# A change to a kernel

A Trainium2 kernel in raw Bass. Each change is traced through the code before it is run; then its result is given, and at the end why.

## The inputs

From the reference program:

~~~python
kernel_name = 'mk_prb_d4_jaxref_r8_b8c64a'
~~~

The reference program's inputs, by name, type and shape:

~~~text
L0_attn_x: float32 [16, 256, 128]
L0_attn_norm_weight: float32 [128]
L0_attn_Wk: float32 [64, 128]
L0_attn_Wv: float32 [128, 128]
L0_attn_Wq: float32 [64, 128]
L0_attn_eta: float32 [64]
L0_attn_Wout: float32 [128, 128]
L0_ffn_W1: float32 [512, 128]
L0_ffn_b1: float32 [512]
L0_ffn_W2: float32 [128, 512]
L0_ffn_b2: float32 [128]
L1_attn_norm_g: float32 [128]
L1_attn_norm_b: float32 [128]
L1_attn_qw: float32 [128, 128]
L1_attn_kw: float32 [128, 128]
L1_attn_vw: float32 [128, 128]
L1_attn_ow: float32 [128, 128]
L1_attn_ob: float32 [128]
L1_attn_ffn_norm_g: float32 [128]
L1_attn_ffn_norm_b: float32 [128]
L1_attn_w1: float32 [256, 128]
L1_attn_b1: float32 [256]
L1_attn_w2: float32 [128, 256]
L1_attn_b2: float32 [128]
L1_ffn_gate_w: float32 [128, 4]
L1_ffn_gate_b: float32 [4]
L1_ffn_dp_w1: float32 [128, 64]
L1_ffn_dp_b1: float32 [64]
L1_ffn_dp_w2: float32 [64, 1]
L1_ffn_dp_b2: float32 [1]
L1_ffn_ew1: float32 [4, 128, 256]
L1_ffn_eb1: float32 [4, 256]
L1_ffn_ew2: float32 [4, 256, 128]
L1_ffn_eb2: float32 [4, 128]
L2_attn_mem_W: float32 [128, 128]
L2_attn_mem_b: float32 [128]
L2_attn_P: float32 [10, 128]
L2_attn_Wi: float32 [128, 128]
L2_attn_bi: float32 [128]
L2_attn_Wl1: float32 [128, 128]
L2_attn_bl1: float32 [128]
L2_attn_Wl2: float32 [128, 128]
L2_attn_bl2: float32 [128]
L2_attn_Wo: float32 [128, 128]
L2_attn_bo: float32 [128]
L2_attn_fgate: float32 [1]
L2_attn_lrate: float32 [1]
L2_attn_Wg: float32 [128, 256]
L2_attn_bg: float32 [128]
L2_attn_W1: float32 [512, 128]
L2_attn_b1: float32 [512]
L2_attn_W2: float32 [128, 512]
L2_attn_b2: float32 [128]
L2_attn_g1: float32 [128]
L2_attn_be1: float32 [128]
L2_attn_g2: float32 [128]
L2_attn_be2: float32 [128]
L2_attn_g3: float32 [128]
L2_attn_be3: float32 [128]
L2_ffn_gate: float32 [128, 8]
L2_ffn_W1: float32 [8, 128, 512]
L2_ffn_b1: float32 [8, 512]
L2_ffn_W2: float32 [8, 512, 128]
L2_ffn_b2: float32 [8, 128]
L2_ffn_Ws1: float32 [128, 512]
L2_ffn_bs1: float32 [512]
L2_ffn_Ws2: float32 [512, 128]
L2_ffn_bs2: float32 [128]
L3_attn_w_qkv: float32 [384, 128]
L3_attn_b_qkv: float32 [384]
L3_attn_w_out: float32 [128, 128]
L3_attn_b_out: float32 [128]
L3_ffn_w1: float32 [8, 128, 512]
L3_ffn_b1: float32 [8, 512]
L3_ffn_w2: float32 [8, 512, 128]
L3_ffn_b2: float32 [8, 128]
L3_ffn_gate_w: float32 [128, 8]
L3_ffn_gate_b: float32 [8]
~~~

## The kernel

This version passes the check below. Parts that the changes do not touch are left out, as marked.

~~~python
from contextlib import ExitStack
import numpy as np
import concourse.bass as bass
from concourse import mybir
ALU = mybir.AluOpType
ACT = mybir.ActivationFunctionType
F32 = mybir.dt.float32
I32 = mybir.dt.int32
BF16 = mybir.dt.bfloat16
AX = mybir.AxisListType.X
T = 4096
NB, S = 16, 256
TW = 512
NT = T // TW
C = 8
NC = S // C
EARLY = [
    ("wk", 128), ("wq", 128), ("wv", 128), ("wout", 128), ("f1", 512), ("f2", 512),
    ("q1", 128), ("k1", 128), ("v1", 128), ("o1", 128), ("w11", 256), ("w12", 256),
    ("gw1", 4), ("dw1", 64), ("dw2", 1),
]
WEIGHTS = [
# ... lines 23 to 26 left out
BIASES = [
# ... lines 28 to 35 left out
CONSTS = [
# ... lines 37 to 41 left out
ECONSTS = [("sel", 1024), ("dq", 256), ("dk", 256)]
def offsets(table):
    at, n = {}, 0
    for name, w in table:
        at[name] = (n, w)
        n += w
    return at, n
WAT, NW = offsets(WEIGHTS)
EAT, NE = offsets(EARLY + ECONSTS)
BAT, NBI = offsets(BIASES)
CAT, NCO = offsets(CONSTS)
def constants():
# ... lines 54 to 82 left out
    c["desc"] = np.tile(8.0 - np.arange(8), (128, 1))
    c["par"] = (p[:, None] // 64 == (p[None, :] // C) % 2)
    c["i40"] = np.tile(np.arange(40)[None, :], (128, 1))
    c["pcol"] = p[:, None]
    c["colr"] = np.tile(np.concatenate([(p // 8) % 4 == r for r in range(4)])[None, :], (128, 1))
    c["colr"] = np.tile(c["colr"], 1)
    return {n: np.asarray(a, np.float32) for n, a in c.items()}
class Eng:
    def __init__(self, sem):
        self.sem, self.n, self.items = sem, 0, []
    def __call__(self, fn, *waits):
        self.items.append((fn, flat(waits), True))
        self.n += 1
        return (self.sem, self.n)
    def chain(self, fn, *waits):
        return self(fn, (self.sem, self.n), *waits)
    def last(self):
        return (self.sem, self.n)
    def dma(self, fn, tok, *waits):
        self.items.append((lambda e: fn(e).then_inc(tok[0], 16), flat(waits), False))
    def play(self, eng):
        seen = {}
        for fn, waits, counted in self.items:
            for sem, v in waits:
                if v > seen.get(id(sem), 0):
                    eng.wait_ge(sem, v)
                    seen[id(sem)] = v
            r = fn(eng)
            if counted:
                r.then_inc(self.sem, 1)
def flat(waits):
    out = []
    for w in waits:
        if isinstance(w, list):
            out += flat(w)
        elif w is not None:
            out.append(w)
    return out
class Ring:
    def __init__(self, ids):
        self.idle = [(k, []) for k in ids]
        self.n = len(self.idle)
    def get(self):
        return self.idle.pop(0)
    def free(self, k, *toks):
        self.idle.append((k, list(toks)))
    def reset(self):
        assert len(self.idle) == self.n
        self.idle = [(k, []) for k, _ in sorted(self.idle)]
def pipe(gens, depth):
    gens = iter(gens)
    live = []
    while True:
        if len(live) < depth:
            g = next(gens, None)
            if g is not None:
                live.append(g)
        if not live:
            return
        for g in list(live):
            if next(g, 1) is not None:
                live.remove(g)
def program(nc, xT, early, wts, bia, con, m1, m2, m3, outT):
    with ExitStack() as ctx:
        def sb(name, shape, dt=F32):
            return ctx.enter_context(nc.sbuf_tensor(name, shape, dt))
        def sem(name):
            return ctx.enter_context(nc.semaphore(name))
        A, V, G, P, SP = (Eng(sem("s_" + n)) for n in ("act", "dve", "pool", "pe", "sp"))
        BIG = [sb(f"big{i}", [128, T]) for i in range(8)]
        WT = sb("wt", [128, NW])
        BI = sb("bi", [128, NBI])
        CO = sb("co", [128, NCO])
        MW = sb("mw", [128, 8192])
        TMP = sb("tmp", [128, 9, TW])
        SM = sb("sm", [128, 1100])
        PS = ctx.enter_context(nc.psum_tensor("ps", [128, 8, 512], F32))
        def W(n, a=0, b=None):
            if n in EAT:
                o, w = EAT[n]
                return MW[:, 2048 + o + a:2048 + o + (w if b is None else b)]
            o, w = WAT[n]
            return WT[:, o + a:o + (w if b is None else b)]
        def B(n, a=0, b=None):
            o, w = BAT[n]
            return BI[:, o + a:o + (w if b is None else b)]
        def K(n, a=0, b=None):
            if n in EAT:
                return W(n, a, b)
            o, w = CAT[n]
            return CO[:, o + a:o + (w if b is None else b)]
        smat = [0]
        def small(n):
            a = smat[0]
            smat[0] += n
            assert smat[0] <= 1100
            return SM[:, a:a + n]
        PB = Ring(range(8))
        TB = Ring(range(9))
        RST = small(32)
        RR = Ring(range(8))
        def mm(out, lhsT, rhs, start=True, stop=True):
            return lambda e: e.matmul(out, lhsT, rhs, start=start, stop=stop)
        def mms(*fs):
            def go(e):
                for f in fs:
                    r = f(e)
                return r
            return go
        def act(out, in_, f, scale=1.0, bias=None, **kw):
            if f == ACT.Copy:
                return lambda e: e.activation(out, in_, f, scale=scale, **kw)
            return lambda e: e.activation(out, in_, f, bias=K("zero")[0:out.shape[0], :] if bias is None else bias,
                                          scale=scale, **kw)
        def tt(out, a, b, op):
            return lambda e: e.tensor_tensor(out, a, b, op)
        def ts(out, a, s1, s2, op0, op1=None):
            if op1 is None:
                return lambda e: e.tensor_scalar(out, a, s1, None, op0)
            return lambda e: e.tensor_scalar(out, a, s1, s2, op0, op1)
        def stt(out, a, s, b, op0, op1):
            return lambda e: e.scalar_tensor_tensor(out=out, in0=a, scalar=s, in1=b, op0=op0, op1=op1)
        def ttr(out, a, b, acc):
            return lambda e: e.tensor_tensor_reduce(out, a, b, 1.0, 0.0, ALU.mult, ALU.add, acc)
        def red(out, a, op=ALU.add):
            return lambda e: e.tensor_reduce(out, a, AX, op)
        def rcp(out, a):
            return lambda e: e.reciprocal(out, a)
        def tr(out, a):
            n = a.shape[0]
            return lambda e: e.transpose(out, a, K("ident")[0:n, 0:n])
        def cp(out, a):
            return lambda e: e.tensor_copy(out, a)
        MU, AD, SU, MX, MN = ALU.mult, ALU.add, ALU.subtract, ALU.max, ALU.min
        def bar():
            toks = [e.last() for e in (A, V, G, P)]
            for e in (A, V, G, P):
                e.items.append((lambda eng: None, toks, False))
            for r in (PB, TB, RR):
                r.reset()
            return toks
        def sl(t):
            return slice(t * TW, (t + 1) * TW)
        s_x, s_w, s_c, s_m1, s_m2, s_m3 = (sem(n) for n in ("d_x", "d_w", "d_c", "d_m1", "d_m2", "d_m3"))
        X = BIG[1]
# ... lines 228 to 235 left out
        def rstd_gen(sq, k, eps, mean, res, floor=None, n=TW):
# ... lines 237 to 254 left out
            res.append((b, p))
        def ln_gen(src, dst, t, eps=None, gb=None, rms=False, wait=()):
            s = sl(t)
            if not rms:
                b, w = PB.get()
                p = P(mm(PS[:, b, :], K("mean"), src[:, s]), w, *wait)
                yield
                v = V(tt(dst[:, s], src[:, s], PS[:, b, :], SU), p)
# ... lines 263 to 279 left out
            if gb is not None and len(gb) == 2:
                yield
                A(act(dst[:, s], dst[:, s], ACT.Identity, bias=gb[1]), v)
        def lin_gen(t, dst, w, src, f, bias=None, scale=1.0):
            b, wt = PB.get()
            p = P(mm(PS[:, b, :], w, src[:, sl(t)]), wt)
            yield
            a = A(act(dst[:, sl(t)], PS[:, b, :], f, bias=bias, scale=scale), p)
            PB.free(b, a)
        def ffn_gen(t, src, w1, b1, nh, func, w2, fin):
            bo, wo = PB.get()
            hs = []
# ... lines 292 to 310 left out
        pipe((ln_gen(X, XN, t) for t in range(NT)), 4)
        bar()
        pipe((ln_gen(XN, XR, t, eps=K("eps6"), gb=[B("nw")], rms=True) for t in range(NT)), 4)
# ... lines 314 to 332 left out
        pipe([g for t in range(NT) for g in (phi_gen(t, KB, W("wk"), EK), phi_gen(t, Q, W("wq")),
                                              lin_gen(t, VT, W("wv"), XR, ACT.Copy))], 4)
        qs = small(8)
# ... lines 336 to 346 left out
        RND = 12582912.0
# ... lines 348 to 354 left out
        def fin0(t):
            def f(b, p):
                V(stt(X[:, sl(t)], PS[:, b, :], B("f2b"), X[:, sl(t)], AD, AD), p)
                return V.chain(tt(X[:, sl(t)], X[:, sl(t)], XN[:, sl(t)], AD))
            return f
        pipe((ffn_gen(t, XN, lambda j: W("f1", 128 * j, 128 * j + 128), lambda j: B("f1b", j, j + 1), 4, ACT.Relu,
                      lambda j: W("f2", 128 * j, 128 * j + 128), fin0(t)) for t in range(NT)), 2)
        bar()
        def cv(buf, c, r=slice(0, 128)):
            return buf[r, 128 * c:128 * c + 128]
        U = BIG[7]
        Mst = U[:, 0:1024].rearrange("p (a d) -> p a d", a=8)
        Mun = U[:, 1024:2048].rearrange("p (a d) -> p a d", a=8)
        EKBL = U[:, 2048:3072].rearrange("p (a h f) -> p a h f", a=8, h=2)
        RT = [U[:, 3072:3776].rearrange("p (j x) -> p j x", j=8), TMP[:, 0:2, :].rearrange("p a n -> p (a n)")[:, 0:704]
              .rearrange("p (j x) -> p j x", j=8)]
        EXP = TMP[:, 2:4, :].rearrange("p a n -> p (a n)")[:, 0:704].rearrange("p (j x) -> p j x", j=8)
# ... lines 372 to 377 left out
        SC = [TMP[:, 6 + i, :] for i in range(2)]
# ... lines 379 to 381 left out
        KEM = [XN[:, 256 * i:256 * i + 256].rearrange("p (k n) -> p k n", k=2) for i in range(2)]
        def sv(i):
            o = SC[i]
            return dict(ek=o[:, 0:64], kap=o[:, 64:65], eb=o[:, 65:66], vs=o[:, 66:67], c=o[:, 67:68],
                        G=o[:, 68:92], e1=o[:, 92:172], rep=o[:, 172:252], B=o[:, 252:260], F=o[:, 260:268],
                        x=o[:, 268:356], t8=o[:, 356:364], kapn=o[:, 364:365], nB=o[:, 365:373],
                        K3=o[:, 373:400], C2=o[:, 400:424], d8=o[:, 424:432], u8=o[:, 432:440])
        st = small(64)
# ... lines 390 to 412 left out
        def outer(a, n, b, m):
            return (a.rearrange("p (x y) -> p x y", y=1).broadcast_to((128, n, m)),
                    b.rearrange("p (x y) -> p x y", x=1).broadcast_to((128, n, m)))
# ... lines 416 to 518 left out
        for _ in prep(0):
# ... lines 520 to 522 left out
        P_, q_ = Pst, qst
# ... lines 524 to 662 left out
        pipe((mo_gen(b_) for b_ in range(NB)), 4)
        bar()
        X = BIG[0]
        XG, XA, QF, KF, YF = BIG[2], BIG[3], BIG[4], BIG[5], BIG[6]
        XN = BIG[1]
        pipe((ln_gen(X, XN, t) for t in range(NT)), 4)
# ... lines 669 to 673 left out
        gsc = small(32)
        def group_norm(src, dst, g_, b_):
            for n in range(NB):
                V.chain(lambda e, n=n: e.bn_stats(bst, src[:, n * S:(n + 1) * S]))
# ... lines 678 to 715 left out
        pipe([g for t in range(NT) for g in (qk_gen(t, W("q1"), QF, "dq"), qk_gen(t, W("k1"), KF, "dk"))], 3)
        bar()
        AB = BIG[7]
        KM = [AB[:, 1024 * i:1024 * i + 1024].rearrange("p (r n) -> p r n", r=4) for i in range(2)]
        VM = [AB[:, 2048 + 1024 * i:3072 + 1024 * i].rearrange("p (a r n) -> p a r n", a=2, r=4) for i in range(2)]
        KT_ = [BIG[6][:, 256 * i:256 * i + 256].rearrange("p (a n) -> p a n", a=2) for i in range(2)]
        VTK = [BIG[6][:, 512 + 256 * i:768 + 256 * i].rearrange("p (a n) -> p a n", a=2) for i in range(2)]
        SBD = [BIG[6][:, 1024 + 128 * i:1152 + 128 * i] for i in range(2)]
        YT = [BIG[6][:, 1280 + 256 * i:1536 + 256 * i] for i in range(2)]
        S1 = [BIG[6][:, 1792 + 1024 * i:2816 + 1024 * i].rearrange("p (a r n) -> p a r n", a=2, r=4) for i in range(2)]
        setfree = [[], []]
# ... lines 727 to 789 left out
        pipe((ret_gen(n) for n in range(NB)), 2)
        bar()
        group_norm(XA, XG, B("fg1"), B("fb1"))
        def fin1(t):
            def f(b, p):
                v = V(stt(X[:, sl(t)], PS[:, b, :], B("b12"), X[:, sl(t)], AD, AD), p)
                return V.chain(tt(X[:, sl(t)], X[:, sl(t)], XA[:, sl(t)], AD))
            return f
# ... lines 798 to 800 left out
        R = [BIG[7][:, 256 * i:256 * i + 256] for i in range(8)]
        def r3(ap, n):
            return ap[:, 0:32 * n].rearrange("p (b e) -> p b e", e=n)
        def bc(ap, n):
            return ap.rearrange("p (b e) -> p b e", e=1).broadcast_to((128, 32, n))
        def logits(wt, n, bias, dst):
            p = P(mms(*[mm(PS[:, 0, n * k:n * k + n], XN[:, 128 * k:128 * k + 128], wt) for k in range(32)]))
            if bias is None:
                V.chain(cp(dst[:, 0:32 * n], PS[:, 0, 0:32 * n]), p)
            else:
                V.chain(tt(r3(dst, n), r3(PS[:, 0, :], n),
                           bias.rearrange("p (b e) -> p b e", b=1).broadcast_to((128, 32, n)), AD), p)
        def softmax8(lg, n, tmp):
            m, z = small(32), small(32)
            V.chain(red(m, r3(lg, n), MX))
            V.chain(tt(r3(lg, n), r3(lg, n), bc(m, n), SU))
            a = A(act(lg[:, 0:32 * n], lg[:, 0:32 * n], ACT.Exp), V.last())
            V.chain(red(z, r3(lg, n)), a)
            V.chain(rcp(z, z))
            V.chain(tt(r3(lg, n), r3(lg, n), bc(z, n), MU))
        def moe(n, nh, w1, b1, func, w2, b2, wtok, waits):
            def gen(t, e_):
                b, w = PB.get()
# ... lines 824 to 829 left out
                PB.free(b, a0)
                def fin(bo, p):
                    v = V(stt(TMP[:, kb, :], PS[:, bo, :], b2(e_), TMP[:, kb, :], AD, MU), p, a0)
                    v2 = V.chain(tt(X[:, sl(t)], X[:, sl(t)], TMP[:, kb, :], AD))
                    TB.free(kb, v2)
                    return v
# ... lines 836 to 890 left out
        pipe((ln_gen(X, XN, t) for t in range(NT)), 4)
# ... lines 892 to 894 left out
        def xt_gen(k, dst):
            b, w = PB.get()
            p = P(mms(*[tr(PS[:, b, 128 * j:128 * j + 128], XN[:, 128 * (k + j):128 * (k + j) + 128])
                        for j in range(4)]), w)
            yield
            a = A(act(dst[:, 128 * k:128 * k + 512], PS[:, b, :], ACT.Copy), p)
            PB.free(b, a)
        pipe((xt_gen(4 * k, XT) for k in range(8)), 2)
        bar()
        d_idx = nc.dram_tensor("d_idx", (4096,), mybir.dt.uint32).ap()
        d_xt = nc.dram_tensor("d_xt", (4096, 136), F32).ap()
        d_acc = nc.dram_tensor("d_acc", (4096, 128), F32).ap()
        d_xs = nc.dram_tensor("d_xs", (5120, 128), F32).ap()
        d_ys = nc.dram_tensor("d_ys", (5120, 128), F32).ap()
# ... lines 909 to 913 left out
        IX = small(32).bitcast(mybir.dt.uint32)
        def views(a, n, b, m):
            return (a[:, 0:n].rearrange("p (x y) -> p x y", y=1).broadcast_to((128, n, m)),
                    b.rearrange("p (x y) -> p x y", x=1).broadcast_to((128, n, m)))
# ... lines 918 to 922 left out
        V.chain(lambda e: e.memset(thr, 0.0))
        def b32(ap):
            return ap.rearrange("p (b e) -> p b e", b=1).broadcast_to((128, 32, 8))
        for bit in range(29, -1, -1):
# ... lines 927 to 934 left out
        def prefix(m, out, tmp):
            p = P(mms(mm(PS[:, 0, 0:256], K("lt"), m), mm(PS[:, 0, 256:512], K("one"), m)), V.last())
            V.chain(cp(tmp, PS[:, 0, 256:512]), p)
            x, y = tmp, out
            for sh in (1, 2, 4, 8, 16):
                V.chain(cp(y[:, 0:8 * sh], x[:, 0:8 * sh]))
                V.chain(tt(y[:, 8 * sh:256], x[:, 8 * sh:256], x[:, 0:256 - 8 * sh], AD))
                x, y = y, x
            V.chain(tt(x, x, PS[:, 0, 256:512], SU))
            V.chain(tt(out, x, PS[:, 0, 0:256], AD))
# ... lines 945 to 961 left out
        OH = BIG[4][:, :].bitcast(BF16).rearrange("p (x n) -> p x n", n=32)
        OL = BIG[5][:, :].bitcast(BF16).rearrange("p (x v n) -> p x v n", v=2, n=16)
        V.chain(tt(OH, *views(ph, 256, K("i40", 0, 32), 32), ALU.is_equal))
        LO = BIG[6][:, 0:2048].bitcast(BF16).rearrange("p (x n) -> p x n", n=16)
# ... lines 966 to 975 left out
        IDX = BIG[6][:, 2048:2048 + 32].bitcast(mybir.dt.uint32).rearrange("p (h l) -> p h l", h=2)
# ... lines 977 to 1006 left out
        def gx(e_):
            return BIG[3][:, 544 * e_:544 * e_ + 544] if e_ < 7 else BIG[7][:, 0:544]
        def experts2():
            YO = [BIG[5][:, 512 * i:512 * i + 512] for i in range(8)]
            def gen(e_):
# ... lines 1012 to 1035 left out
                kk, aa = hs[3]
                p = P(mm(PS[:, bo, :], MW[:, 4096 + 512 * e_ + 384:4096 + 512 * e_ + 512], TMP[:, kk, :],
                         start=False, stop=True), aa)
                TB.free(kk, p)
                yield
                k, w = TB.get()
                a = A(act(TMP[:, k, :], PS[:, bo, :], ACT.Identity, bias=B("m2b2", e_, e_ + 1)), p, w)
                yield
                p = P(mms(*[tr(PS[:, bo, 128 * q:128 * q + 128], TMP[:, k, 128 * q:128 * q + 128]) for q in range(4)]), a)
                TB.free(k, p)
                yield
                for q in range(4):
                    v = V(ts(YO[e_][:, 128 * q:128 * q + 128], PS[:, bo, 128 * q:128 * q + 128],
                             gx(e_)[:, 136 * q + 128 + e_:136 * q + 129 + e_], None, MU), p)
                PB.free(bo, v)
                before = (s_s[e_ - 1], 64) if e_ else (s_z, 64)
                for q in range(4):
                    c = 4 * e_ + q
                    src = YO[e_][:, 128 * q:128 * q + 128]
                    G.dma(lambda e, src=src, c=c: e.indirect_dma_start(
                        d_acc, bass.IndirectOffsetOnAxis(ap=IX[:, c:c + 1], axis=0), src, None, compute_op=AD),
                        (s_s[e_], 0), v, before)
            pipe((gen(e_) for e_ in range(8)), 2)
            s_a = sem("d_a")
            SP.dma(lambda e: e.dma_start(BIG[6][:, :].rearrange("p (b d) -> p b d", b=32),
                                         d_acc.rearrange("(b p) d -> p b d", p=128)), (s_a, 16), (s_s[7], 64), bar())
            for k in range(8):
                b, w = PB.get()
                p = P(mms(*[tr(PS[:, b, 128 * q:128 * q + 128], BIG[6][:, 512 * k + 128 * q:512 * k + 128 * q + 128])
                            for q in range(4)]), w, (s_a, 16))
                v = V(tt(X[:, 512 * k:512 * k + 512], X[:, 512 * k:512 * k + 512], PS[:, b, :], AD), p)
                PB.free(b, v)
        XP = DG[0:32, 0:2048].rearrange("p (b d) -> p b d", b=16)
        for q_ in range(4):
            b, w = PB.get()
            p = P(mms(*[tr(PS[0:32, b, 128 * j:128 * j + 128],
                           XN[:, 256 * (4 * q_ + j) + 96:256 * (4 * q_ + j) + 128]) for j in range(4)]), w)
            a = A(act(XP[:, 4 * q_:4 * q_ + 4, :], PS[0:32, b, :].rearrange("p (b d) -> p b d", b=4), ACT.Copy), p)
            PB.free(b, a)
        bar()
        wm, wz = small(32), small(32)
        SCL = 128 ** -0.5
        def win_gen(k):
            half = k % 2
            nk = 160 if half else 128
            q0 = 128 * k
            b, w = PB.get()
            p = P(mm(PS[:, b, 0:nk], XN[:, q0:q0 + 128], XN[:, q0 + 128 - nk:q0 + 128]), w)
            yield
            kt, w = TB.get()
            sc_ = TMP[:, kt, 0:nk]
            v = V(stt(sc_, PS[:, b, 0:nk], SCL, K("band") if half else K("band0"), MU, AD), p, w)
            PB.free(b, v)
            v = V.chain(red(wm[:, k:k + 1], sc_, MX))
            v = V.chain(ts(wm[:, k:k + 1], wm[:, k:k + 1], -1.0, None, MU))
            yield
            a = A(act(sc_, sc_, ACT.Exp, bias=wm[:, k:k + 1], accum_out=wz[:, k:k + 1]), v)
            yield
            v = V(rcp(wz[:, k:k + 1], wz[:, k:k + 1]), a)
            v = V.chain(ts(sc_, sc_, wz[:, k:k + 1], None, MU))
            yield
            b, w = PB.get()
            fs = [tr(PS[:, b, 0:128], sc_[:, nk - 128:nk])]
            if half:
                fs.append(tr(PS[0:32, b, 128:256], sc_[:, 0:32]))
            p = P(mms(*fs), v, w)
            yield
            a = A(act(TMP[:, kt, 256:384], PS[:, b, 0:128], ACT.Copy), p)
            if half:
                a = A(act(TMP[0:32, kt, 384:512], PS[0:32, b, 128:256], ACT.Copy), p)
            yield
            fs = [mm(PS[:, b, 256:384], XT3[:, k, :], TMP[:, kt, 256:384], stop=not half)]
            if half:
                fs.append(mm(PS[:, b, 256:384], XP[:, k // 2, :], TMP[0:32, kt, 384:512], start=False))
            p = P(mms(*fs), a)
            TB.free(kt, p)
            yield
            v = V(tt(X1[:, q0:q0 + 128], PS[:, b, 256:384], XN[:, q0:q0 + 128], AD), p)
            PB.free(b, v)
        pipe((win_gen(k) for k in range(32)), 4)
        bar()
        pipe((ln_gen(X1, X1, t, gb=[B("g21"), B("be21")]) for t in range(NT)), 4)
        bar()
        def kn_gen(src, dst, n0, n):
            k, w = TB.get()
            a = A(act(TMP[:, k, 0:n], src[:, n0:n0 + n], ACT.Square), w)
            yield
            res = []
            yield from rstd_gen(a, k, None, False, res, 1e-12, n)
            b, p = res[0]
            v = V(tt(dst[:, n0:n0 + n], src[:, n0:n0 + n], PS[:, b, 0:n], MU), p)
            PB.free(b, v)
        pk = small(50)
# ... lines 1129 to 1131 left out
        bim = small(1)
        V(tt(bim, B("memb"), B("bi"), SU))
        bar()
        DF = DG
        def mem_gen(kn, kp, h1, h2, df, n0, n):
            s = slice(n0, n0 + n)
            b, w = PB.get()
            p = P(mm(PS[:, b, 0:n], W("wi"), kn[:, s]), w)
            yield
            k, w = TB.get()
            a = A(act(TMP[:, k, 0:n], PS[:, b, 0:n], ACT.Identity, bias=B("bi")), p, w)
            PB.free(b, a)
            yield
            b, w = PB.get()
            p = P(mm(PS[:, b, 0:n], W("wl1"), TMP[:, k, 0:n]), a, w)
            yield
            k2, w = TB.get()
            a = A(act(TMP[:, k2, 0:n], PS[:, b, 0:n], ACT.Silu, bias=B("bl1")), p, w)
            PB.free(b, a)
            yield
            b, w = PB.get()
            p = P(mm(PS[:, b, 0:n], W("wl2"), TMP[:, k2, 0:n]), a, w)
            TB.free(k2, p)
            yield
            a = A(act(h2[:, s], PS[:, b, 0:n], ACT.Silu, bias=B("bl2")), p)
            PB.free(b, a)
            yield
            b, w = PB.get()
            p = P(mm(PS[:, b, 0:n], W("memT"), h2[:, s]), a, w)
            yield
            v = V(stt(df[:, s], PS[:, b, 0:n], B("memb"), TMP[:, k, 0:n], AD, SU), p)
            PB.free(b, v)
            TB.free(k, v)
# ... lines 1165 to 1169 left out
        PB = Ring(range(7))
        def gr_gen(k, n, h2, df):
            s = slice(128 * k, 128 * k + n)
            b, w = PB.get()
            p = P(mms(tr(PS[0:n, b, 0:128], h2[:, s]),
                      tr(PS[0:n, b, 128:256], df[:, s])), w)
            yield
            kt, w = TB.get()
            a = A(act(TMP[0:n, kt, 0:256], PS[0:n, b, 0:256], ACT.Copy), p, w)
            PB.free(b, a)
            yield
            last = n != 128
            p = P(mm(PS[:, 7, 0:128], TMP[0:n, kt, 0:128], TMP[0:n, kt, 128:256], start=(k == 0 and not last), stop=last), a)
            TB.free(kt, p)
        pipe([gr_gen(k, 128, H2, DF) for k in range(32)] + [gr_gen(0, 10, ph2, pdf)], 3)
        wnew = TMP[:, 8, 0:128]
# ... lines 1186 to 1192 left out
        PB = Ring(range(8))
        TB = Ring(range(8))
        MO = KN
        def mo2_gen(t):
# ... lines 1197 to 1200 left out
            k, w = TB.get()
            a = A(act(TMP[:, k, :], PS[:, b, :], ACT.Identity, bias=B("memb")), p, w)
            PB.free(b, a)
            yield
            b, w = PB.get()
            p = P(mm(PS[:, b, :], W("wo2"), TMP[:, k, :]), a, w)
            yield
            a = A(act(MO[:, s], PS[:, b, :], ACT.Identity, bias=B("bo2")), p)
            PB.free(b, a)
            yield
# ... lines 1211 to 1213 left out
            yield
            a = A(act(TMP[:, k, :], PS[:, b, :], ACT.Sigmoid, bias=B("bg")), p)
            PB.free(b, a)
            yield
            v = V(tt(DG[:, s], X1[:, s], MO[:, s], SU), a)
            v = V.chain(tt(DG[:, s], DG[:, s], TMP[:, k, :], MU))
            TB.free(k, v)
# ... lines 1221 to 1223 left out
        pipe((mo2_gen(t) for t in range(NT)), 3)
        bar()
        TB = Ring(range(9))
        X2 = DG
        pipe((ln_gen(DG, X2, t, gb=[B("g22"), B("be22")]) for t in range(NT)), 4)
        bar()
        def fin2(t):
            def f(b, p):
                return V(stt(H1[:, sl(t)], PS[:, b, :], B("b22"), X2[:, sl(t)], AD, AD), p)
            return f
# ... lines 1234 to 1236 left out
        pipe((ln_gen(H1, H1, t, gb=[B("g23"), B("be23")]) for t in range(NT)), 4)
        bar()
        fetch2()
        def fin2s(t):
            def f(b, p):
                v = V(stt(X[:, sl(t)], PS[:, b, :], B("bs2"), X[:, sl(t)], AD, AD), p)
                return V.chain(tt(X[:, sl(t)], X[:, sl(t)], H1[:, sl(t)], AD))
            return f
# ... lines 1245 to 1248 left out
        mw_free = bar()
        SP.dma(lambda e: e.dma_start(MW[:, :], m3), (s_m3, 16), mw_free, (s_m2, 16))
        pipe((ln_gen(X, XN, t) for t in range(NT)), 4)
        bar()
        XU = BIG[5]
# ... lines 1254 to 1259 left out
        p3 = r3(R[0], 8)
        V.chain(red(m, p3, MX))
        V.chain(tt(p3, p3, bc(m, 8), ALU.is_equal))
        V.chain(tt(p3, p3, K("desc").rearrange("p (b e) -> p b e", b=1).broadcast_to((128, 32, 8)), MU))
        V.chain(red(m, p3, MX))
        V.chain(tt(p3, p3, bc(m, 8), ALU.is_equal))
        SCR = BIG[7][:, 3072:4096]
# ... lines 1267 to 1269 left out
        EXI, IXP = SCR[:, 600:640].bitcast(I32), IX
        V.chain(red(cnt, R[0].rearrange("p (b e) -> p e b", e=8)))
        p = P(mm(PS[:, 1, 0:8], K("one"), cnt), V.last())
        V.chain(ts(e1, PS[:, 1, 0:8], 127.0, None, AD), p)
        V.chain(cp(nt.bitcast(I32), e1))
        V.chain(ts(e1.bitcast(I32), nt.bitcast(I32), 7, None, ALU.arith_shift_right))
        V.chain(cp(nt, e1.bitcast(I32)))
        V.chain(cp(e1, nt))
        x, y = e1, e2
        for sh in (1, 2, 4):
            V.chain(cp(y[:, 0:sh], x[:, 0:sh]))
            V.chain(tt(y[:, sh:8], x[:, sh:8], x[:, 0:8 - sh], AD))
            x, y = y, x
        pre, tot = R[1], R[2]
        prefix(R[0], pre, tot)
        V.chain(tt(y, x, nt, SU))
        V.chain(ts(y, y, 128.0, None, MU))
        V.chain(tt(r3(pre, 8), r3(pre, 8), b32(y), AD))
        V.chain(tt(pre, pre, R[0], MU))
        V.chain(red(m, r3(pre, 8)))
        vix = V.chain(cp(IXP, m))
        for k in range(32):
            G.dma(lambda e, k=k: e.indirect_dma_start(
                d_xs, bass.IndirectOffsetOnAxis(ap=IXP[:, k:k + 1], axis=0), XU3[:, k, :], None),
                (s_sx, 0), vix, A.last(), (s_zx, 80))
        V.chain(tt(oh, *views(K("i40"), 40, x, 8), ALU.is_ge))
        V.chain(red(expf, oh))
        V.chain(ts(expf, expf, 7.0, None, MN))
        V.chain(cp(EXI, expf))
        V.chain(tt(oh, *views(expf, 40, K("i40", 0, 8), 8), ALU.is_equal))
        V.chain(ts(ohT, expf, K("pcol"), None, ALU.is_equal))
        pr4 = TMP[:, 0:3, :].rearrange("p a n -> p (a n)")[:, 0:1280].rearrange("p (i j e) -> p i j e", j=4, e=8)
        V.chain(tt(pr4, oh.rearrange("p i (j e) -> p i j e", j=1).broadcast_to((128, 40, 4, 8)),
                   B("m3b1").rearrange("p (i e j) -> p i j e", i=1, e=8).broadcast_to((128, 40, 4, 8)), MU))
        V.chain(red(b1t, pr4))
        bar()
        XSA, XSB = BIG[6], BIG[7][:, 2048:3072]
        xs3 = d_xs.rearrange("(i p) d -> p i d", p=128)
        ys3 = d_ys.rearrange("(i p) d -> p i d", p=128)
        def tile(i):
            return XSA[:, 128 * i:128 * i + 128] if i < 32 else XSB[:, 128 * (i - 32):128 * (i - 31)]
        for g_ in range(5):
            sbv = (XSA[:, 1024 * g_:1024 * g_ + 1024] if g_ < 4 else XSB).rearrange("p (i d) -> p i d", i=8)
            SP.dma(lambda e, g_=g_, sbv=sbv: e.dma_start(sbv, xs3[:, 8 * g_:8 * g_ + 8, :]), (s_lx[g_], 16), (s_sx, 512))
        QF, KF, VF, CF = BIG[2], BIG[3], BIG[4], BIG[5]
        pipe([g for t in range(NT) for g in (lin_gen(t, QF, W("qkv", 0, 128), XN, ACT.Identity, bias=B("bqkv", 0, 1)),
                                              lin_gen(t, KF, W("qkv", 128, 256), XN, ACT.Identity, bias=B("bqkv", 1, 2)))], 4)
        VF3 = VF[:, :].rearrange("p (b d) -> p b d", b=32)
        def v3_gen(k):
            b, w = PB.get()
            p = P(mms(*[mm(PS[:, b, 128 * j:128 * j + 128], XN[:, 128 * (k + j):128 * (k + j) + 128], W("qkv", 256, 384))
                        for j in range(4)]), w)
            yield
            v = V(tt(VF3[:, k:k + 4, :], PS[:, b, :].rearrange("p (b d) -> p b d", b=4),
                     B("bv3").rearrange("p (b d) -> p b d", b=1).broadcast_to((128, 4, 128)), AD), p)
            PB.free(b, v)
        pipe((v3_gen(4 * k) for k in range(8)), 2)
        bar()
        def e3_gen(i):
            b, w = PB.get()
            p = P(tr(PS[:, b, 0:128], tile(i)), w, (s_lx[i // 8], 16), (s_m3, 16))
            yield
            k, w = TB.get()
            a = A(act(TMP[:, k, 0:128], PS[:, b, 0:128], ACT.Copy), p, w)
            yield
            def first(e, k=k, b=b):
                x = e.value_load(EXI[0:1, i:i + 1], min_val=0, max_val=7)
                return e.matmul(PS[:, b, :], TMP[:, k, 0:128], MW[:, bass.ds(x * 512, 512)], start=True, stop=True)
            p = P(first, a)
            TB.free(k, p)
            yield
            k, w = TB.get()
            v = V(cp(TMP[:, k, :], PS[:, b, :]), p, w)
            yield
            p = P(mms(*[tr(PS[:, b, 128 * j:128 * j + 128], TMP[:, k, 128 * j:128 * j + 128]) for j in range(4)]), v)
            yield
            for j in range(4):
                if j % 4 == 3:
                    v = V(ts(TMP[:, k, 384:512], PS[:, b, 384:512], b1t[:, i, 3:4], 0.0, AD, MX), p, a)
                else:
                    a = A(act(TMP[:, k, 128 * j:128 * j + 128], PS[:, b, 128 * j:128 * j + 128], ACT.Relu,
                              bias=b1t[:, i, j:j + 1]), p)
            PB.free(b, a, v)
            yield
            b, w = PB.get()
            def second(e, k=k, b=b):
                x = e.value_load(EXI[0:1, i:i + 1], min_val=0, max_val=7)
                e.matmul(PS[:, b, 0:128], ohT[:, i:i + 1].broadcast_to((128, 128)), W("b2r"), start=True, stop=False)
                for j in range(4):
                    r = e.matmul(PS[:, b, 0:128], TMP[:, k, 128 * j:128 * j + 128],
                                 MW[:, bass.ds(x * 512 + (4096 + 128 * j), 128)], start=False, stop=(j == 3))
                return r
            p = P(second, a, v, w)
            TB.free(k, p)
            yield
            v = V(cp(tile(i), PS[:, b, 0:128]), p)
            PB.free(b, v)
            if i % 8 == 7:
                g_ = i // 8
                sbv = (XSA[:, 1024 * g_:1024 * g_ + 1024] if g_ < 4 else XSB).rearrange("p (i d) -> p i d", i=8)
                SP.dma(lambda e: e.dma_start(ys3[:, 8 * g_:8 * g_ + 8, :], sbv), (s_wy, 16 * g_ + 16), v)
        pipe((e3_gen(i) for i in range(40)), 4)
        for e_ in (A, V, G, P):
            e_.items.append((lambda eng: None, [(s_wy, 80)], False))
        bar()
        YG = BIG[1][:, :].rearrange("p (b d) -> p b d", b=32)
        def y3_gather(k):
            G.dma(lambda e: e.indirect_dma_start(
                YG[:, k, :], None, d_ys, bass.IndirectOffsetOnAxis(ap=IXP[:, k:k + 1], axis=0)), (s_gy, 0), (s_wy, 80))
        EN = CF
        esum = small(8)
        def en_gen(t):
            k, w = TB.get()
            a = A(act(TMP[:, k, :], QF[:, sl(t)], ACT.Square), w)
            yield
            b, w = PB.get()
            p = P(mm(PS[:, b, :], K("s8"), TMP[:, k, :]), a, w)
            TB.free(k, p)
            yield
            a = A(act(EN[:, sl(t)], PS[:, b, :], ACT.Sqrt, accum_out=esum[:, t:t + 1]), p)
            PB.free(b, a)
        pipe((en_gen(t) for t in range(NT)), 3)
        bar()
        et = small(2)
        V(red(et[:, 0:1], esum))
        p = P(mm(PS[:, 0, 0:1], K("one"), et[:, 0:1]), V.last())
        V(ts(et[:, 1:2], PS[:, 0, 0:1], 0.1 / (128.0 * T), None, MU), p)
        V.chain(ts(EN[:, :], EN[:, :], et[:, 1:2], None, ALU.is_gt))
        V.chain(tt(KF[:, :], KF[:, :], EN[:, :], MU))
        bar()
        ISQ = float(np.float32(1.0) / np.sqrt(np.float32(8.0)))
        QM = [BIG[6][:, 1024 * i:1024 * i + 1024].rearrange("p (r n) -> p r n", r=4) for i in range(2)]
        VM = [BIG[6][:, 2048 + 1024 * i:3072 + 1024 * i].rearrange("p (a r n) -> p a r n", a=2, r=4) for i in range(2)]
        PP = [BIG[7][:, 512 * i:512 * i + 512].rearrange("p (a n) -> p a n", a=2) for i in range(8)]
        PTT = [BIG[5][:, 512 * i:512 * i + 512].rearrange("p (a n) -> p a n", a=2) for i in range(8)]
        prg = Ring(range(8))
        ptr = Ring(range(8))
        mxr = Ring(range(8))
        mx = small(16)
        ZZ = [small(32) for _ in range(2)]
        setfree = [[], []]
        con_ = {}
        def at_gen(n, h_):
            i = n % 2
            c0 = n * S
            g_, r = h_ // 4, h_ % 4
            r32 = slice(32 * g_, 32 * g_ + 32)
            if h_ == 0:
                w0 = setfree[i]
                vq = [V(ts(QM[i][:, q, :], QF[:, c0:c0 + S], K("rm", q, q + 1), None, MU), w0) for q in range(4)]
                gv = [G(tt(VM[i][:, h], VF3[:, 2 * n + h, :].rearrange("p (r n) -> p r n", r=1).broadcast_to((128, 4, 128)),
                           K("colr").rearrange("p (r n) -> p r n", r=4), MU), w0) for h in range(2)]
                y3_gather(2 * n)
                y3_gather(2 * n + 1)
                con_[n] = (vq, gv, w0) + PB.get()
            vq, gv, w0, bo, wo = con_[n]
            b, w = PB.get()
            p = P(mms(*[mm(PS[:, b, 256 * h:256 * h + 256], QM[i][r32, r, 128 * h:128 * h + 128],
                           KF[r32, c0:c0 + S]) for h in range(2)]), vq, w)
            yield
            m_, wm_ = mxr.get()
            mm_ = mx[:, 2 * m_:2 * m_ + 2]
            v = V(red(mm_, PS[:, b, :].rearrange("p (h n) -> p h n", h=2), MX), p, wm_)
            v = V.chain(ts(mm_, mm_, -ISQ, None, MU))
            yield
            kp, wp = prg.get()
            for h in range(2):
                a = A(act(PP[kp][:, h, :], PS[:, b, 256 * h:256 * h + 256], ACT.Exp, scale=ISQ,
                          bias=mm_[:, h:h + 1], accum_out=ZZ[i][:, 16 * h + h_:16 * h + h_ + 1]), v, wp, w0)
            mxr.free(m_, a)
            PB.free(b, a)
            yield
            b, w = PB.get()
            p = P(mms(*[tr(PS[:, b, 256 * jh + 128 * ih:256 * jh + 128 * ih + 128],
                           PP[kp][:, ih, 128 * jh:128 * jh + 128]) for jh in range(2) for ih in range(2)]), a, w)
            prg.free(kp, p)
            yield
            kt, wt = ptr.get()
            f = PTT[kt]
            if r % 2:
                a2 = A(act(f, PS[:, b, :].rearrange("p (a n) -> p a n", a=2), ACT.Copy), p, wt)
            else:
                a2 = V(cp(f, PS[:, b, :].rearrange("p (a n) -> p a n", a=2)), p, wt)
            PB.free(b, a2)
            yield
            py = P(mms(*[mm(PS[r32, bo, 0:256], VM[i][:, jh, r, r32], PTT[kt][:, jh, :],
                            start=(r == 0 and jh == 0), stop=(r == 3 and jh == 1)) for jh in range(2)]), a2, gv, wo)
            ptr.free(kt, py)
            if h_ < 15:
                return
            yield
            k2, w2 = TB.get()
            v = V(rcp(ZZ[i], ZZ[i]), a)
            v = V.chain(cp(TMP[:, k2, 0:256].rearrange("p (a d) -> p a d", d=8),
                           ZZ[i].rearrange("p (a d) -> p a d", d=1).broadcast_to((128, 32, 8))), w2)
            k, w = TB.get()
            a = A(act(TMP[:, k, 0:256], PS[:, bo, 0:256], ACT.Copy), py, w)
            p = P(mms(*[mm(PS[:, bo, 128 * h:128 * h + 128], TMP[:, k2, 128 * h:128 * h + 128], K("ident"))
                        for h in range(2)]), v, a)
            TB.free(k2, p)
            yield
            v = V(tt(TMP[:, k, 0:256], TMP[:, k, 0:256], PS[:, bo, 0:256], MU), p)
            yield
            p = P(mm(PS[:, bo, 0:256], W("w3o"), TMP[:, k, 0:256]), v)
            TB.free(k, p)
            yield
            v = V(stt(X[:, c0:c0 + S], PS[:, bo, 0:256], B("bo3"), X[:, c0:c0 + S], AD, AD), p)
            PB.free(bo, v)
            setfree[i] = [v, py, p]
        pipe((at_gen(n, h_) for n in range(NB) for h_ in range(16)), 6)
        bar()
        for k in range(8):
            b, w = PB.get()
            p = P(mms(*[tr(PS[:, b, 128 * q:128 * q + 128], YG[:, 4 * k + q, :]) for q in range(4)]), w, (s_gy, 512))
            v = V(tt(X[:, 512 * k:512 * k + 512], X[:, 512 * k:512 * k + 512], PS[:, b, :], AD), p)
            PB.free(b, v)
        done = bar()
        s_o = sem("d_o")
        SP.dma(lambda e: e.dma_start(outT, X[:, :]), (s_o, 16), done)
        SP.items.append((lambda eng: None, [(s_o, 16)], False))
        block = ctx.enter_context(nc.Block())
        @block.sync
        def _(e):
            SP.play(e)
        @block.scalar
        def _(e):
            A.play(e)
        @block.vector
        def _(e):
            V.play(e)
        @block.gpsimd
        def _(e):
            G.play(e)
        @block.tensor
        def _(e):
            P.play(e)
def kernel(**inp):
    import concourse.bacc as bacc
    from concourse.bass_utils import run_bass_kernel_spmd as run
    f = {k: np.asarray(v) for k, v in inp.items()}
    def pad(a):
        out = np.zeros((128, a.shape[1]), np.float32)
        out[:a.shape[0]] = a
        return out
    def blocks(a):
        n = a.shape[0] // 128
        return a.reshape(n, 128, a.shape[1]).transpose(1, 0, 2).reshape(128, -1)
    def col(a):
        return a.reshape(-1, 128).T
    def row(a):
        return np.broadcast_to(a.reshape(1, -1), (128, a.size))
    L0, L1, L2, L3 = "L0_attn_", "L1_attn_", "L2_attn_", "L3_attn_"
    w = dict(
        wk=np.concatenate([f[L0 + "Wk"].T] * 2, 1), wq=np.concatenate([f[L0 + "Wq"].T] * 2, 1), wv=f[L0 + "Wv"].T,
        wout=f[L0 + "Wout"].T, f1=f["L0_ffn_W1"].T, f2=blocks(f["L0_ffn_W2"].T),
        q1=f[L1 + "qw"].T, k1=f[L1 + "kw"].T, v1=f[L1 + "vw"].T, o1=f[L1 + "ow"].T, w11=f[L1 + "w1"].T,
        w12=blocks(f[L1 + "w2"].T), gw1=f["L1_ffn_gate_w"], dw1=f["L1_ffn_dp_w1"], dw2=pad(f["L1_ffn_dp_w2"]),
        wi=f[L2 + "Wi"].T, wl1=f[L2 + "Wl1"].T, wl2=f[L2 + "Wl2"].T, memT=f[L2 + "mem_W"].T, wo2=f[L2 + "Wo"].T,
        wg=blocks(f[L2 + "Wg"].T), w21=f[L2 + "W1"].T, w22=blocks(f[L2 + "W2"].T), gw2=f["L2_ffn_gate"],
        ws1=f["L2_ffn_Ws1"], ws2=blocks(f["L2_ffn_Ws2"]), pT=f[L2 + "P"].T,
        qkv=f[L3 + "w_qkv"].T, w3o=f[L3 + "w_out"].T, gw3=f["L3_ffn_gate_w"],
        b2r=pad(f["L3_ffn_b2"]))
    b = dict(
# ... lines 1533 to 1538 left out
        memb=col(f[L2 + "mem_b"]), bi=col(f[L2 + "bi"]), bl1=col(f[L2 + "bl1"]), bl2=col(f[L2 + "bl2"]),
        bo2=col(f[L2 + "bo"]), fgate=row(f[L2 + "fgate"]), lrate=row(f[L2 + "lrate"]), bg=col(f[L2 + "bg"]),
        b21=col(f[L2 + "b1"]), b22=col(f[L2 + "b2"]), g21=col(f[L2 + "g1"]), be21=col(f[L2 + "be1"]),
        g22=col(f[L2 + "g2"]), be22=col(f[L2 + "be2"]), g23=col(f[L2 + "g3"]), be23=col(f[L2 + "be3"]),
# ... lines 1543 to 1545 left out
        gb3=row(f["L3_ffn_gate_b"]), bv3=row(f[L3 + "b_qkv"][256:384]))
    def moe(w1, w2):
        e = w1.shape[0]
        return np.concatenate([w1.transpose(1, 0, 2).reshape(128, -1),
                               w2.reshape(e, -1, 128, 128).transpose(2, 0, 1, 3).reshape(128, -1)], 1)
    c = constants()
    arrays = {
        "xT": f["L0_attn_x"].reshape(NB, NC, C, 128).transpose(3, 1, 0, 2).reshape(128, T),
        "early": np.concatenate([w[n] for n, _ in EARLY] + [c[n] for n, _ in ECONSTS], 1),
        "wts": np.concatenate([w[n] for n, _ in WEIGHTS], 1),
# ... lines 1556 to 1563 left out
    args = [nc.dram_tensor(k, v.shape, F32, kind="ExternalInput").ap() for k, v in arrays.items()]
    args.append(nc.dram_tensor("outT", (128, T), F32, kind="ExternalOutput").ap())
    program(nc, *args)
    r = run(nc, [arrays], core_ids=[0])
    return np.ascontiguousarray(r.results[0]["outT"].T).reshape(NB, S, 128)
~~~

## The check

Each version is built for the chip and then run in the instruction-level simulator with its race detector on. The run must end, and the outputs must be finite and agree with the reference within bounds. A version can fail by a data race, a semaphore race, a deadlock, NaN or inf, wrong values, a read of memory that it has not written, or a refusal by the build. The simulator fills memory that was never written with NaN and refuses most reads of bytes that still belong to an earlier tile.

## Change 1, to the kernel above

~~~diff
--- before.py
+++ after.py
@@ -1398,85 +1398,143 @@
         V.chain(tt(KF[:, :], KF[:, :], EN[:, :], MU))
         bar()
         ISQ = float(np.float32(1.0) / np.sqrt(np.float32(8.0)))
-        QM = [BIG[6][:, 1024 * i:1024 * i + 1024].rearrange("p (r n) -> p r n", r=4) for i in range(2)]
-        VM = [BIG[6][:, 2048 + 1024 * i:3072 + 1024 * i].rearrange("p (a r n) -> p a r n", a=2, r=4) for i in range(2)]
-        PP = [BIG[7][:, 512 * i:512 * i + 512].rearrange("p (a n) -> p a n", a=2) for i in range(8)]
-        PTT = [BIG[5][:, 512 * i:512 * i + 512].rearrange("p (a n) -> p a n", a=2) for i in range(8)]
-        prg = Ring(range(8))
+        def half(buf, i):
+            return buf[:, 2048 * i:2048 * i + 2048].bitcast(BF16).rearrange("p (h n) -> p h n", h=16)
+        sets = [(half(MW, 0), half(MW, 1)), (half(MW, 2), half(MW, 3)), (half(BIG[5], 0), half(BIG[5], 1))]
+        PTT = [BIG[6][:, 512 * i:512 * i + 512].rearrange("p (a n) -> p a n", a=2) for i in range(8)]
+        AT = BIG[7]
+        PQ = [[AT[:, 768 * i + 384 * j:768 * i + 384 * j + 384].bitcast(BF16).rearrange("p (a n) -> p a n", a=3)
+               for j in range(2)] for i in range(2)]
+        V9 = [AT[:, 1536 + 288 * i:1824 + 288 * i].rearrange("p (a h d) -> p a h d", a=2, d=9) for i in range(2)]
+        RES = AT[:, 2112:2368]
+        M3 = [AT[:, 2368 + 128 * i:2496 + 128 * i].bitcast(BF16) for i in range(2)]
+        MXB = [AT[:, 2624 + 48 * i:2672 + 48 * i].bitcast(BF16).rearrange("p (a k h) -> p a k h", a=2, h=16)
+               for i in range(2)]
+        MX_ = [AT[:, 2720 + 32 * i:2752 + 32 * i].rearrange("p (a h) -> p a h", a=2) for i in range(2)]
+        MXR = AT[:, 2784:2816].rearrange("p (a h) -> p a h", a=2)
+        IDB = AT[:, 2816:2880].bitcast(BF16)
+        ZR = [AT[:, 2880 + 32 * i:2912 + 32 * i].rearrange("p (a h) -> p a h", a=2) for i in range(2)]
+        d_pt = nc.dram_tensor("d_pt", (NB, 2, 3, 128, 256), BF16).ap()
+        d_mr = nc.dram_tensor("d_mr", (NB, 48, 256), BF16).ap()
+        s_pw, s_st, s_mw, s_mr = ([sem(f"d_{n_}{i}") for i in range(2)] for n_ in ("pw", "st", "mw", "mr"))
+        V(cp(IDB, K("ident")))
+        for q_, k_ in sets:
+            V(lambda e, k_=k_: e.memset(k_[32:64], 1.0))
+        for i in range(2):
+            V(lambda e, i=i: e.memset(V9[i], 1.0))
+        bar()
         ptr = Ring(range(8))
-        mxr = Ring(range(8))
-        mx = small(16)
-        ZZ = [small(32) for _ in range(2)]
-        setfree = [[], []]
-        con_ = {}
+        v9free, setdone, maxtok, scored, bld = [[], []], {}, {}, {}, {}
+        QROW = (0, 0, 0, 1, 1, 2)
+        KROW = (0, 1, 2, 0, 1, 0)
+        def build(n):
+            i, st_ = n % 2, sets[n % 3]
+            c0 = n * S
+            k_ = n // 2
+            for j, src in ((0, QF), (1, KF)):
+                x_ = src[:, c0:c0 + S]
+                pq = PQ[i][j]
+                G.chain(cp(pq[:, 0, :], x_), *([(s_pw[i], 32 * k_)] if k_ else []))
+                G.chain(tt(RES, x_, pq[:, 0, :], SU))
+                G.chain(cp(pq[:, 1, :], RES))
+                G.chain(tt(RES, RES, pq[:, 1, :], SU))
+                g = G.chain(cp(pq[:, 2, :], RES))
+                SP.dma(lambda e, j=j, pq=pq: e.dma_start(d_pt[n, j].rearrange("a p n -> p a n"), pq), (s_pw[i], 0), g)
+            for j, rows in ((0, QROW), (1, KROW)):
+                for t, part in enumerate(rows):
+                    SP.dma(lambda e, j=j, t=t, part=part: e.dma_start(
+                        st_[j][8 * t:8 * t + 8], d_pt[n, j, part].rearrange("(h d) n -> d h n", d=8)),
+                        (s_st[i], 0), (s_pw[i], 32 * k_ + 32), setdone.get(n - 3), scored.get(n - 2))
+            bld[n] = (s_st[i], 192 * k_ + 192)
+        def max_gen(n, h_):
+            i = n % 2
+            qs, ks = sets[n % 3]
+            b, w = PB.get()
+            p = P(mms(*[mm(PS[:, b, 256 * a_:256 * a_ + 256], qs[0:48, h_, 128 * a_:128 * a_ + 128], ks[0:48, h_, :])
+                        for a_ in range(2)]), bld[n], w)
+            if h_ == 15:
+                scored[n] = p
+            yield
+            v = V(red(MX_[i][:, :, h_], PS[:, b, :].rearrange("p (h n) -> p h n", h=2), MX), p)
+            PB.free(b, v)
+            if h_ < 15:
+                return
+            yield
+            V.chain(ts(MX_[i], MX_[i], -1.0, None, MU))
+            V.chain(cp(MXB[i][:, :, 0, :], MX_[i]), maxtok.get(n - 2))
+            V.chain(tt(MXR, MX_[i], MXB[i][:, :, 0, :], SU))
+            V.chain(cp(MXB[i][:, :, 1, :], MXR))
+            V.chain(tt(MXR, MXR, MXB[i][:, :, 1, :], SU))
+            v = V.chain(cp(MXB[i][:, :, 2, :], MXR))
+            b, w = PB.get()
+            p = P(mms(*[mm(PS[0:48, b, 128 * a_:128 * a_ + 128], MXB[i][:, a_].rearrange("p k h -> p (k h)"), IDB)
+                        for a_ in range(2)]), v, w)
+            yield
+            k_ = n // 2
+            v = V(cp(M3[i][0:48, :], PS[0:48, b, 0:256]), p, *([(s_mw[i], 16 * k_)] if k_ else []))
+            PB.free(b, v)
+            maxtok[n] = p
+            SP.dma(lambda e: e.dma_start(d_mr[n], M3[i][0:48, :]), (s_mw[i], 0), v)
+            SP.dma(lambda e: e.dma_start(qs[48:51].rearrange("p h n -> p (h n)"),
+                                         d_mr[n].rearrange("(k h) n -> k (h n)", k=3)),
+                   (s_mr[i], 0), (s_mw[i], 16 * k_ + 16), setdone.get(n - 2))
         def at_gen(n, h_):
             i = n % 2
             c0 = n * S
-            g_, r = h_ // 4, h_ % 4
-            r32 = slice(32 * g_, 32 * g_ + 32)
+            qs, ks = sets[n % 3]
             if h_ == 0:
-                w0 = setfree[i]
-                vq = [V(ts(QM[i][:, q, :], QF[:, c0:c0 + S], K("rm", q, q + 1), None, MU), w0) for q in range(4)]
-                gv = [G(tt(VM[i][:, h], VF3[:, 2 * n + h, :].rearrange("p (r n) -> p r n", r=1).broadcast_to((128, 4, 128)),
-                           K("colr").rearrange("p (r n) -> p r n", r=4), MU), w0) for h in range(2)]
+                if n + 2 < NB:
+                    build(n + 2)
                 y3_gather(2 * n)
                 y3_gather(2 * n + 1)
-                con_[n] = (vq, gv, w0) + PB.get()
-            vq, gv, w0, bo, wo = con_[n]
-            b, w = PB.get()
-            p = P(mms(*[mm(PS[:, b, 256 * h:256 * h + 256], QM[i][r32, r, 128 * h:128 * h + 128],
-                           KF[r32, c0:c0 + S]) for h in range(2)]), vq, w)
-            yield
-            m_, wm_ = mxr.get()
-            mm_ = mx[:, 2 * m_:2 * m_ + 2]
-            v = V(red(mm_, PS[:, b, :].rearrange("p (h n) -> p h n", h=2), MX), p, wm_)
-            v = V.chain(ts(mm_, mm_, -ISQ, None, MU))
-            yield
-            kp, wp = prg.get()
-            for h in range(2):
-                a = A(act(PP[kp][:, h, :], PS[:, b, 256 * h:256 * h + 256], ACT.Exp, scale=ISQ,
-                          bias=mm_[:, h:h + 1], accum_out=ZZ[i][:, 16 * h + h_:16 * h + h_ + 1]), v, wp, w0)
-            mxr.free(m_, a)
+                g = G(cp(V9[i][:, :, :, 0:8], VF3[:, 2 * n:2 * n + 2, :].rearrange("p a (h d) -> p a h d", d=8)), v9free[i])
+                con_[n] = (g,) + PB.get()
+            g, bo, wo = con_[n]
+            b, w = PB.get()
+            p = P(mms(*[mm(PS[:, b, 256 * jh:256 * jh + 256], ks[0:51, h_, 128 * jh:128 * jh + 128], qs[0:51, h_, :])
+                        for jh in range(2)]), (s_mr[i], 16 * (n // 2) + 16), w)
+            yield
+            kt, wt = ptr.get()
+            a = A(act(PTT[kt], PS[:, b, :].rearrange("p (a n) -> p a n", a=2), ACT.Exp, scale=ISQ), p, wt)
             PB.free(b, a)
             yield
-            b, w = PB.get()
-            p = P(mms(*[tr(PS[:, b, 256 * jh + 128 * ih:256 * jh + 128 * ih + 128],
-                           PP[kp][:, ih, 128 * jh:128 * jh + 128]) for jh in range(2) for ih in range(2)]), a, w)
-            prg.free(kp, p)
-            yield
-            kt, wt = ptr.get()
-            f = PTT[kt]
-            if r % 2:
-                a2 = A(act(f, PS[:, b, :].rearrange("p (a n) -> p a n", a=2), ACT.Copy), p, wt)
-            else:
-                a2 = V(cp(f, PS[:, b, :].rearrange("p (a n) -> p a n", a=2)), p, wt)
-            PB.free(b, a2)
-            yield
-            py = P(mms(*[mm(PS[r32, bo, 0:256], VM[i][:, jh, r, r32], PTT[kt][:, jh, :],
-                            start=(r == 0 and jh == 0), stop=(r == 3 and jh == 1)) for jh in range(2)]), a2, gv, wo)
+            py = P(mms(*[mm(PS[:, bo, 144 * ih + 9 * h_:144 * ih + 9 * h_ + 9], PTT[kt][:, jh, 128 * ih:128 * ih + 128],
+                            V9[i][:, jh, h_, :], start=(jh == 0), stop=(jh == 1)) for ih in range(2) for jh in range(2)]),
+                   a, g, wo)
             ptr.free(kt, py)
             if h_ < 15:
                 return
-            yield
-            k2, w2 = TB.get()
-            v = V(rcp(ZZ[i], ZZ[i]), a)
-            v = V.chain(cp(TMP[:, k2, 0:256].rearrange("p (a d) -> p a d", d=8),
-                           ZZ[i].rearrange("p (a d) -> p a d", d=1).broadcast_to((128, 32, 8))), w2)
+            v9free[i] = [py]
+            setdone[n] = py
+            yield
+            c9 = PS[:, bo, 0:288].rearrange("p (a h d) -> p a h d", a=2, d=9)
+            v = V(rcp(ZR[i], c9[:, :, :, 8]), py)
             k, w = TB.get()
-            a = A(act(TMP[:, k, 0:256], PS[:, bo, 0:256], ACT.Copy), py, w)
-            p = P(mms(*[mm(PS[:, bo, 128 * h:128 * h + 128], TMP[:, k2, 128 * h:128 * h + 128], K("ident"))
-                        for h in range(2)]), v, a)
-            TB.free(k2, p)
-            yield
-            v = V(tt(TMP[:, k, 0:256], TMP[:, k, 0:256], PS[:, bo, 0:256], MU), p)
-            yield
-            p = P(mm(PS[:, bo, 0:256], W("w3o"), TMP[:, k, 0:256]), v)
+            c8 = TMP[:, k, 0:256].rearrange("p (a h d) -> p a h d", a=2, d=8)
+            v = V.chain(tt(c8, c9[:, :, :, 0:8],
+                           ZR[i].rearrange("p a (h d) -> p a h d", d=1).broadcast_to((128, 2, 16, 8)), MU), w)
+            yield
+            p = P(mms(*[tr(PS[:, bo, 128 * a_:128 * a_ + 128], TMP[:, k, 128 * a_:128 * a_ + 128]) for a_ in range(2)]), v)
+            yield
+            a = A(act(TMP[:, k, 256:512], PS[:, bo, 0:256], ACT.Copy), p)
+            yield
+            p = P(mm(PS[:, bo, 0:256], W("w3o"), TMP[:, k, 256:512]), a)
             TB.free(k, p)
             yield
             v = V(stt(X[:, c0:c0 + S], PS[:, bo, 0:256], B("bo3"), X[:, c0:c0 + S], AD, AD), p)
             PB.free(bo, v)
-            setfree[i] = [v, py, p]
-        pipe((at_gen(n, h_) for n in range(NB) for h_ in range(16)), 6)
+        con_ = {}
+        build(0)
+        build(1)
+        def order():
+            for n in range(NB):
+                for h_ in range(16):
+                    yield at_gen(n, h_)
+                    if n + 1 < NB and h_ < 8:
+                        yield max_gen(n + 1, 2 * h_)
+                        yield max_gen(n + 1, 2 * h_ + 1)
+        pipe((max_gen(0, h_) for h_ in range(16)), 6)
+        pipe(order(), 6)
         bar()
         for k in range(8):
             b, w = PB.get()
~~~

### Trace

1. The diff, in order.
- The old `QM`, `VM`, `PP`, `PTT` and rings `prg`, `mxr` go. `sets` gives three (q, k) bf16 pairs in `MW` and `BIG[5]`. `PTT` moves to `BIG[6]`, and `BIG[7]` is carved into `PQ`, `V9`, `RES`, `M3`, `MXB`, `MX_`, `MXR`, `IDB`, `ZR`.
- DRAM `d_pt` and `d_mr` and semaphore pairs `s_pw`, `s_st`, `s_mw`, `s_mr` are new. Memsets write `k_[32:64]` and `V9`.
- `build(n)` splits q and k into three bf16 parts on GpSimd, then makes 2 stores and 12 loads on SP.
- `max_gen` computes scores, row maxima and their split, and sends them through `d_mr` to rows 48 to 50 of q.
- `at_gen` does 51-row matmuls, an exp, a 9-column value product, then normalises, transposes and projects.
- `order()` interleaves `max_gen(n + 1, ...)` with `at_gen(n, ...)`.

2. Do the carvings overlap? In `BIG[7]`: `PQ` 0 to 1536, `V9` to 2112, `RES` to 2368, `M3` to 2624, `MXB` to 2720 (48 floats are 96 bf16, 2·3·16), `MX_` to 2784, `MXR` to 2816, `IDB` to 2880, `ZR` to 2944. They are disjoint and inside 4096. `half(MW, 3)` ends at 8192. The gather indices are `IXP = IX`, taken from `small`, so they are not overwritten.

3. Are the old contents finished with? `MW` held the last expert weights, read in `e3_gen`. Each compute engine then waits `(s_wy, 80)`, which also covers the `BIG[6]` and `BIG[7]` stores, and a `bar()`. `EN` in `BIG[5]` is read by `tt(KF, KF, EN)` just before the next `bar()`. `W("w3o")` is not in `EARLY`, so it comes from `WT`. These moves hold.

4. Who writes the 51 rows? Loads fill `8 * t` to `8 * t + 8` for t = 0 to 5, rows 0 to 47, on both sides. K rows 48 to 50 come from `memset(k_[32:64], 1.0)`. Q rows 48 to 50 come from the `d_mr` load. `max_gen` reads only `0:48`, and `at_gen` waits `(s_mr[i], 16 * (n // 2) + 16)`. The memset also touches rows 32 to 47 before the loads. SP has no bar, but its loads follow `s_pw`, whose stores wait on a GpSimd token after the bar, so the chain is closed.

5. Counts. `s_pw[i]` rises 32 per build and its next user waits `32 * k_`. `s_st[i]` rises 12·16 = 192, matching `192 * k_ + 192`. `build(n + 2)` reuses `s_st[i]` behind `scored.get(n)`. For n = 1, `max_gen(1, 15)` has set that entry before `at_gen(1, 0)` starts. `s_mw` and `s_mr` rise 16 per n. The thresholds agree.

6. The three-set rotation: `build(n)` overwrites `sets[n % 3]`, last used by `at_gen(n - 3, ...)`. The protecting wait is `setdone.get(n - 3)`, evaluated when `build` is called, and `.get` gives `None` if the key is absent; `flat` drops `None`. Is the key present each time?

`build(n + 2)` is called in the first step of `at_gen(n, 0)`, so it needs `setdone[n - 1]`. That is set in the third step of `at_gen(n - 1, 15)`: step one is the score matmul, step two the exp, step three `py` and `setdone[n] = py`.

7. Run `pipe(order(), 6)`. Each round adds at most one generator, then advances every live one by a step, oldest first. An `at_gen` with `h_ < 15` lives three rounds, a `max_gen` with `h_ < 15` two. From h_ = 8 only `at_gen` is yielded. Let `at_gen(0, 15)` enter in round r; live then are heads 13, 14, 15, below six. In round r+1 `at_gen(1, 0)` enters. That round head 15 takes its second step (the exp), then `at_gen(1, 0)` takes its first and calls `build(3)`. `setdone` is still empty; key 0 appears in round r+2. So `build(3)` gets `None`, and its target is `sets[0]`.

For n = 0, `build(2)` targets the fresh `sets[2]`, harmless. A middle call, `build(7)` from `at_gen(5, 0)`, needs `setdone[4]` and misses it by the same round. The last, `build(15)` from `at_gen(13, 0)`, likewise needs `setdone[12]`.

8. Does another wait order those loads? The loads of `build(3)` wait `(s_pw[1], 64)` and `scored.get(1)`. The stores behind `s_pw` wait on GpSimd tokens. That chain waits its own engine and `(s_pw[1], 32)`; GpSimd's earlier `V9` copy for n = 0 has an empty `v9free`. `scored[1]` is the TensorE token of `max_gen(1, 15)`, issued before `at_gen(0, 8)`.

SP's earlier `d_mr` load for n = 1 waits `(s_mw[1], 16)`, behind a Vector copy that waits the TensorE product in step three of `max_gen(1, 15)`. If that generator enters in round q, the product is issued in round q+2, after the first step of head 8 and before that of head 9. So SP knows TensorE only that far. Score matmuls of heads 9 to 15 read `ks[0:51, h_, ...]` and `qs[0:51, h_, :]` of `sets[0]` with no order against the loads writing rows 0 to 47 of all 16 heads. The Trainium skill's overview says engines run in parallel and synchronise only through semaphores. The GpSimd work in `build(3)` may delay the loads in time, but a delay is no order. This is a data race.

9. Remaining places. For the `d_mr` load, `setdone.get(n - 2)` is asked in the fourth step of `max_gen(n, 15)`, during `at_gen(n - 1, 9)` or so, long after `at_gen(n - 2, 15)` stored its key; this one closes. `V9` is rewritten behind `v9free[i]`, which holds `py` of n - 2 by then.

10. PSUM groups: each (ih, h_) region runs start then stop consecutively. The Trainium skill's PSUM page says `first_mm` clears the bank's bits but not data, so finished neighbouring columns survive. Vector reads `c9` only after `py`, and the transposes into the same bank wait for the Vector token. GpSimd touches only SBUF. No earlier failure appears.

11. Weighing: the missing `setdone` wait is met at `build(3)`, and fixed by emission order rather than luck. Values may well come out right in one timing, yet the detector should report the SP load into `sets[0]` against TensorE reads. Unprinted bodies do not bear on this. The forecast is a data race.

Verdict before the run: it fails with a data race (chance of passing: 6 in 100).

### Result

The version failed with a data race.

~~~text
RaceCondition: Single-core race (core 0)
WRITE(mw) without proper synchronization with prior op READ(mw) which is PE instruction #4932, but this WRITE is only synchronized with PE instructions through #4930. The current op is SDMA packets on HWDGE queue of SP (qSPDynamicHW) engines 0,1,2,3,4,5,6,7 (#80 on engine 0).
Prior Instruction I-28976 :  PE Matmult out=[dt.float32@ps_set+3840:[[4096, 128], [1, 256]]] in=[dt.bfloat16@mw_set+2304:[[16384, 51], [1, 256]], dt.bfloat16@mw_set+6528:[[16384, 51], [1, 128]]] start_tensor_calc=True stop_tensor_calc=True tile_size=(64, 128) tile_position=(0, 0)  update:S[s_pe]++1
Current Instruction I-171 :  SP DMACopy wait:S[s_pe]>=2074 out=[dt.bfloat16@mw_set:[[16384, 8], [256, 16], [1, 256]]] in=[dt.bfloat16@d_pt_set+589824:[[256, 8], [2048, 16], [1, 256]]] queue=qSPDynamicHW mode=Copy oob_is_err=True cce_op=AluOpType.bypass single_packet=False ant_dge_precooked=True  update:S[d_st1]+=16
~~~

## Trying a fix

Steps 6 to 8 found it. Offset 589824 is three times 196608, hence `build(3)`; `mw_set+2304` is head 9 of `sets[0]`, PE #4932. `s_pe>=2074` fits `scored.get(1)`. `build` must run after `setdone[n - 1]` exists; moving its call suffices.

~~~diff
--- before.py
+++ after.py
@@ -1483,7 +1483,7 @@
             c0 = n * S
             qs, ks = sets[n % 3]
+            if h_ == 2 and n + 2 < NB:
+                build(n + 2)
             if h_ == 0:
-                if n + 2 < NB:
-                    build(n + 2)
                 y3_gather(2 * n)
                 y3_gather(2 * n + 1)
~~~

At head 2, `at_gen(n - 1, 15)` has emitted `py`, so the loads wait for every read of that set. `bld[n + 2]` still exists before `max_gen(n + 2, 0)`. No semaphore count changes. SP now waits for an older TensorE product that needs only earlier SP work, so no cycle is seen. What remains is a fault hidden behind the race, in the untested softmax path or its DMAs; passing is likely. Chance of passing: 85 in 100.

The patched version passed the check.

The pass confirms that calling `build(n + 2)` at head 2 closes the gap, and no second fault showed; the patched version was not run on a chip. It cures the fault: the loads now really wait for `py` of the set's last user. The split and its loads are now emitted two heads later. The `.get` lookups remain, so an absent key would still mean no wait; indexing `setdone` for n of 3 or more would show it.

## Why change 1 failed

A wait exists only if its token is in hand when the instruction is emitted: `.get` returns `None` for a key not yet stored, and `flat` drops it. The Trainium skill's architecture page has the engines meet only through semaphores, and no other wait ordered these loads after the reads of heads 9 to 15. Before the change, `setfree[i]` was stored two values of n ahead, long before `at_gen(n, 0)` read it.

The result on a chip can be wrong: the same page calls unsynchronised access to the same memory a real hazard. Whether the loads would land early enough there to do so was not tried.

The trace in hindsight. The forecast before the first run was right. Step 7 decided it by counting the rounds of `pipe`, and step 8 then bounded what SP knows of TensorE, which the message bears out. Recounted, 32 and 192 per build, the `BIG[7]` bounds and the calls `build(7)` and `build(15)` all stand. The first run stopped at `build(3)` and did not reach the later overwrites; the patched version ran through them and passed. That pass also agrees with steps 9 and 10, which found the remaining waits and the PSUM groups in order. The trace named no second fault, and none appeared.

To carry over. When a generator pipeline fetches a completion token with `.get` while the program is being emitted, count the rounds to see whether the token is stored before the lookup, because a missing key silently becomes no wait at all.
